# Bucket histogram rebuilt as a two-digit outer-product count on TensorE, with its scratch overlaid on the shared room buffer

A Trainium2 kernel in raw Bass, reviewed for correctness before it was run.

## The reference

~~~python
import numpy as np
import jax
import jax.numpy as jnp
def _softmax(x, axis=-1):
    return jax.nn.softmax(x, axis=axis)
def _gelu(x):
    return jax.nn.gelu(x, approximate=True)
def _silu(x):
    return jax.nn.silu(x)
def _sigmoid(x):
    return jax.nn.sigmoid(x)
def _layernorm(x, axis=-1, eps=1e-05):
    m = jnp.mean(x, axis=axis, keepdims=True)
    v = jnp.var(x, axis=axis, keepdims=True)
    return (x - m) / jnp.sqrt(v + eps)
def _scatter_add(tgt, idx, src, axis=0):
    return tgt.at[idx].add(src)
def _segment_sum(src, seg, n):
    return jax.ops.segment_sum(src, seg, n)
kernel_name = 'mk_rec_standalone_d1_rec_r8_c1280c'
def setup_inputs(seed: int=0):
    np.random.seed(seed)
    _w = jnp.asarray
    def _rec_inputs():
        import jax
        import jax.numpy as jnp
        _rk = jax.random.key(seed)
        r_users = jax.random.randint(jax.random.fold_in(_rk, 1), (1024,), 72, 99964, jnp.int32)
        r_items = jax.random.randint(jax.random.fold_in(_rk, 2), (1024,), 69, 199973, jnp.int32)
        return (r_users, r_items)
    r_users, r_items = _rec_inputs()
    def _L0_rec_setup():
        import jax, jax.numpy as jnp
        import numpy as np
        N_USERS = 12500
        N_ITEMS = 25000
        N_NODES = N_USERS + N_ITEMS
        NNZ = 375000
        DIM = 64
        LM_DIM = 64
        M_PHI = 1000
        N_LAYERS = 3
        SELECTED_K = 1000
        BATCH = 1024
        def _l2norm(x, eps=1e-12):
            return x / jnp.maximum(jnp.linalg.norm(x, axis=1, keepdims=True), eps)
        def _spmm(rows, cols, vals, x):
            return jax.ops.segment_sum(vals[:, None] * x[cols], rows, num_segments=N_NODES)
        key = jax.random.key(seed)
        ks = jax.random.split(key, 12)
        users = jax.random.randint(ks[0], (BATCH,), 0, N_USERS, dtype=jnp.int32)
        items = jax.random.randint(ks[1], (BATCH,), 0, N_ITEMS, dtype=jnp.int32)
        user_emb = 0.1 * jax.random.normal(ks[2], (N_USERS, DIM), jnp.float32)
        item_emb = 0.1 * jax.random.normal(ks[3], (N_ITEMS, DIM), jnp.float32)
        rows = jax.random.randint(ks[4], (NNZ,), 0, N_NODES, dtype=jnp.int32)
        cols = jax.random.randint(ks[5], (NNZ,), 0, N_NODES, dtype=jnp.int32)
        vals = jax.random.uniform(ks[6], (NNZ,), jnp.float32) * 0.1
        phi3 = jax.random.normal(ks[7], (N_USERS, DIM), jnp.float32) * 0.05
        phi4 = jax.random.normal(ks[8], (DIM, M_PHI), jnp.float32) * 0.05
        phi2 = jax.random.normal(ks[9], (N_USERS, M_PHI), jnp.float32) * 0.05
        user_lm_T = _l2norm(jax.random.normal(ks[10], (M_PHI, LM_DIM), jnp.float32))
        item_lm = _l2norm(jax.random.normal(ks[11], (N_ITEMS, LM_DIM), jnp.float32))
        return {'users': users, 'items': items, 'user_emb': user_emb, 'item_emb': item_emb, 'rows': rows, 'cols': cols, 'vals': vals, 'phi3': phi3, 'phi4': phi4, 'phi2': phi2, 'user_lm_T': user_lm_T, 'item_lm': item_lm}
    _L0_rec_all = _L0_rec_setup()
    _L0_rec_in = {k: v for k, v in _L0_rec_all.items() if k in ('user_emb', 'item_emb', 'rows', 'cols', 'vals', 'phi3', 'phi4', 'phi2', 'user_lm_T', 'item_lm')}
    del _L0_rec_all
    return {'r_users': r_users, 'r_items': r_items, 'L0_rec_user_emb': _L0_rec_in['user_emb'], 'L0_rec_item_emb': _L0_rec_in['item_emb'], 'L0_rec_rows': _L0_rec_in['rows'], 'L0_rec_cols': _L0_rec_in['cols'], 'L0_rec_vals': _L0_rec_in['vals'], 'L0_rec_phi3': _L0_rec_in['phi3'], 'L0_rec_phi4': _L0_rec_in['phi4'], 'L0_rec_phi2': _L0_rec_in['phi2'], 'L0_rec_user_lm_T': _L0_rec_in['user_lm_T'], 'L0_rec_item_lm': _L0_rec_in['item_lm']}
def reference(r_users, r_items, L0_rec_user_emb, L0_rec_item_emb, L0_rec_rows, L0_rec_cols, L0_rec_vals, L0_rec_phi3, L0_rec_phi4, L0_rec_phi2, L0_rec_user_lm_T, L0_rec_item_lm):
    import jax
    import jax.numpy as jnp
    def _L0_rec_ref(users, items, user_emb, item_emb, rows, cols, vals, phi3, phi4, phi2, user_lm_T, item_lm):
        import jax, jax.numpy as jnp
        import numpy as np
        N_USERS = 12500
        N_ITEMS = 25000
        N_NODES = N_USERS + N_ITEMS
        NNZ = 375000
        DIM = 64
        LM_DIM = 64
        M_PHI = 1000
        N_LAYERS = 3
        SELECTED_K = 1000
        BATCH = 1024
        def _l2norm(x, eps=1e-12):
            return x / jnp.maximum(jnp.linalg.norm(x, axis=1, keepdims=True), eps)
        def _spmm(rows, cols, vals, x):
            return jax.ops.segment_sum(vals[:, None] * x[cols], rows, num_segments=N_NODES)
        all_emb = jnp.concatenate([user_emb, item_emb], axis=0)
        acc = all_emb
        e = all_emb
        for _ in range(N_LAYERS):
            e = _spmm(rows, cols, vals, e)
            acc = acc + e
        light_out = acc / (N_LAYERS + 1)
        users_id_emb = light_out[:N_USERS]
        items_id_emb = light_out[N_USERS:]
        k = SELECTED_K
        phi1 = phi3 @ phi4
        ulm_t = user_lm_T[:k]
        user_lm = 0.1 * (phi1[:, :k] @ ulm_t) + 0.9 * (phi2[:, :k] @ ulm_t)
        gamma_id = jnp.sum(users_id_emb[users] * items_id_emb[items], axis=1)
        gamma_lm = jnp.sum(user_lm[users] * item_lm[items], axis=1)
        return 0.5 * gamma_id + gamma_lm
    y = _L0_rec_ref(r_users, r_items, L0_rec_user_emb, L0_rec_item_emb, L0_rec_rows, L0_rec_cols, L0_rec_vals, L0_rec_phi3, L0_rec_phi4, L0_rec_phi2, L0_rec_user_lm_T, L0_rec_item_lm)
    return y
_drawn_inputs = setup_inputs
def setup_inputs(seed=0):
    import zlib
    import numpy as np
    out = dict(_drawn_inputs(seed))
    spreads = {}
    factors = {'L0_rec_user_emb': 5.663,
     'L0_rec_item_emb': 4.475,
     'L0_rec_vals': 8.0,
     'L0_rec_phi3': 3.19,
     'L0_rec_phi4': 5.081}
    for name, (base, spread) in spreads.items():
        noise = np.random.default_rng([zlib.crc32(name.encode()), seed]).standard_normal(out[name].shape)
        drawn = base * np.exp(spread * noise) if base else spread * noise
        out[name] = jnp.asarray(drawn.astype(out[name].dtype))
    for name, factor in factors.items():
        out[name] = (out[name] * factor).astype(out[name].dtype)
    return out
~~~

## The kernel before

This version passed the check below.

Parts that the change does not touch are left out, as marked.

~~~python
import numpy as np
import concourse.bass as bass
from concourse import mybir
from contextlib import ExitStack
def rec_kernel(nc, r_users, r_items, user_emb, item_emb, rows, cols, vals, phi3, phi4, phi2, user_lm_T,
               item_lm, out):
    f32, f16, i32, i16 = mybir.dt.float32, mybir.dt.float16, mybir.dt.int32, mybir.dt.int16
    ALU = mybir.AluOpType
    ACT = mybir.ActivationFunctionType
    AX = mybir.AxisListType
    P = 128
    N_USERS, DIM = user_emb.shape
    N_ITEMS = item_emb.shape[0]
    N_NODES = N_USERS + N_ITEMS
    NNZ = rows.shape[0]
    BATCH = r_users.shape[0]
    M_PHI = phi2.shape[1]
    LAYERS = 3
    BLOCKS = -(-N_NODES // P)
    BUCKETS = BLOCKS + 1
    STREAMS = 5
    FULL = NNZ // P
    TAIL = NNZ - FULL * P
    SCOLS = -(-(FULL + 1) // (2 * STREAMS)) * 2
    COLS = SCOLS * STREAMS
    SBODIES = SCOLS // 2
    HALF = 8
    SETS = -(-((COLS * P + BUCKETS * P) // P) // (4 * HALF)) * 2
    CHUNKS = SETS * 2 * HALF
    LOOK_BODIES = SETS // 2
    BODIES = CHUNKS // (2 * HALF)
    MAPCOLS = -(-CHUNKS // P)
    GROUPS = BATCH // P
    SLOTS = 2 * GROUPS
    KT = 8
    CREDIT = 1
    KS = M_PHI // KT
    tables = [nc.dram_tensor(f"table{l}", (P * BUCKETS, DIM), f32, kind="Internal").ap() for l in range(LAYERS)]
    sorted_dram = nc.dram_tensor("sorted_edges", (P * CHUNKS, 3), f32, kind="Internal").ap()
    first_dram = nc.dram_tensor("chunk_first_node", (MAPCOLS * P,), f16, kind="Internal").ap()
    nodes_dram = nc.dram_tensor("batch_nodes", (P * SLOTS,), f32, kind="Internal").ap()
    ctx = ExitStack()
    with ctx:
        def sb(name, shape, dt=f32):
            return ctx.enter_context(nc.sbuf_tensor(name, shape, dt))
        def pb(name, shape, dt=f32):
            return ctx.enter_context(nc.psum_tensor(name, shape, dt))
        def sem(name):
            return ctx.enter_context(nc.semaphore(name))
        acc = sb("acc", [P, (BUCKETS + HALF - 1) * DIM])
        raw_rows = acc[:, 0:COLS].bitcast(i32)
        raw_cols = acc[:, COLS:2 * COLS].bitcast(i32)
        raw_vals = acc[:, 2 * COLS:3 * COLS]
        scratch_i = acc[:, 3 * COLS:4 * COLS].bitcast(i32)
        hi = acc[:, 4 * COLS:5 * COLS]
        rec = sb("rec", [P, COLS, 3])
        rec_s = rec[:, :, :].rearrange("p (s c) f -> p s c f", s=STREAMS)
        srt = sb("srt", [P, CHUNKS, 3])
        phi2_g = srt[:, :, :].rearrange("p c f -> p (c f)")[:, 0:GROUPS * M_PHI].rearrange("p (g m) -> p g m", g=GROUPS)
        def carver(flat):
            at = [0]
            def carve(shape, dt=f32):
                width = int(np.prod(shape[1:]))
                words = width if dt in (f32, i32) else -(-width // 2)
                part = flat[0:shape[0], at[0]:at[0] + words]
                at[0] += words
                assert at[0] <= flat.shape[1]
                if dt != f32:
# ... lines 69 to 71 left out
                names = "abc"[:len(shape) - 1]
                return part.rearrange(f"p ({' '.join(names)}) -> p {' '.join(names)}", **dict(zip(names, shape[1:])))
            return carve
        after_sort = carver(rec[:, :, :].rearrange("p c f -> p (c f)"))
        after_layers = carver(acc[:, :])
        room = sb("room", [P, 5 * P * HALF + 256])
        for_sort = carver(room[:, :])
        for_layers = carver(room[:, :])
        KB = 3
        BP = BUCKETS // KB
        TS = 8
        TW = CHUNKS // TS
        iota_i = sb("iota_i", [P, BUCKETS], i32)
        iota_b = sb("iota_b", [P, BUCKETS], f16)
        iota_r = sb("iota_r", [P, P])
        tmap_i = sb("tmap_i", [P, MAPCOLS], i32)
        tmap = sb("tmap", [P, MAPCOLS])
        ident = sb("ident", [P, P])
        assert CHUNKS % 8 == 0 and BUCKETS % 3 == 0
        ident_h = sb("ident_h", [P, P], f16)
        ones = sb("ones", [P, P], f16)
        below = sb("below", [P, P], f16)
        rest = sb("rest", [P, P], f16)
        onehot = for_sort([P, 2, STREAMS, BUCKETS], f16)
        picked = for_sort([P, BUCKETS])
        pos = sb("pos", [P, 2, STREAMS])
        pos_i = sb("pos_i", [P, 2, STREAMS], i32)
# ... lines 99 to 103 left out
        base = for_sort([P, STREAMS + 1, BUCKETS])
        cnt = for_sort([P, BUCKETS])
        cnt_i = for_sort([P, BUCKETS], i32)
        nch_i = for_sort([P, BUCKETS], i32)
        nch = for_sort([P, BUCKETS])
        ends = for_sort([P, BUCKETS])
        zero_b = for_sort([P, BUCKETS])
        blk = sb("blk", [P, MAPCOLS])
        first_16 = sb("first_16", [P, MAPCOLS], f16)
        ahead = sb("ahead", [1, CHUNKS], i16)
        first_d = acc[:, 0:CHUNKS]
        window = sb("window", [1, CHUNKS // HALF], i32)
        first = sb("first", [P, CHUNKS], f16)
        zero_h = sb("zero_h", [P, P], f16)
        zero_w = sb("zero_w", [P, HALF * DIM], f16)
        val = sb("val", [P, 2, HALF])
        part_node_i = sb("part_node_i", [P, KB], i32)
        part_node = sb("part_node", [P, KB])
        wantedT = sb("wantedT", [BP, KB, P], f16)
        wanted_at = sb("wanted_at", [P, CHUNKS], f16)
        low = sb("low", [P, 2, HALF])
        flags = sb("flags", [P, CHUNKS], f16)
        wanted = sb("wanted", [P, BUCKETS], f16)
        wanted_8 = sb("wanted_8", [P, 2, HALF], f16)
        look_low = sb("look_low", [P, 2, HALF])
        look = for_layers([P, 2, HALF, P], f16)
        lookT = for_layers([P, 2, HALF, P], f16)
        row_base = sb("row_base", [P, 1])
# ... lines 132 to 178 left out
        banks = [pb(f"bank{i}", [P, 512]) for i in range(8)]
        count = [banks[s][:, 0:BUCKETS] for s in range(STREAMS)]
        s_load = sem("s_load")
        s_tab0 = sem("s_tab0")
        s_batch = sem("s_batch")
        s_lmw = sem("s_lmw")
        s_const = sem("s_const")
        s_vconst = sem("s_vconst")
        s_tail = sem("s_tail")
        s_prep = sem("s_prep")
        s_records = sem("s_records")
        s_ridx = sem("s_ridx")
        s_lmg = sem("s_lmg")
        s_hoh = [sem(f"s_hoh{h}") for h in range(2)]
        s_hused = [sem(f"s_hused{h}") for h in range(2)]
        s_zsrt = sem("s_zsrt")
        s_base = sem("s_base")
        s_roh = [sem(f"s_roh{h}") for h in range(2)]
        s_rank = [sem(f"s_rank{h}") for h in range(2)]
        s_read = [sem(f"s_read{h}") for h in range(2)]
        s_rused = [sem(f"s_rused{h}") for h in range(2)]
        s_recs = [sem(f"s_recs{h}") for h in range(2)]
        s_pos = [sem(f"s_pos{h}") for h in range(2)]
        s_pc = sem("s_pc")
        s_scat = [sem(f"s_scat{h}") for h in range(2)]
        s_mapo = sem("s_mapo")
        s_map = sem("s_map")
# ... lines 206 to 254 left out
        UR = N_USERS - U0 * P
        I0 = P - UR
        IB = (N_ITEMS - I0) // P
        IR = N_ITEMS - I0 - IB * P
        @block.sync
        def _(sp):
            sp.wait_ge(s_tail, 3)
            for raw, dram in ((raw_rows, rows), (raw_cols, cols), (raw_vals, vals)):
                sp.dma_start(raw[:, 0:FULL], dram[0:FULL * P].rearrange("(p n) -> p n", p=P)).then_inc(s_load, 16)
                sp.dma_start(raw[0:TAIL, FULL:FULL + 1], dram[FULL * P:NNZ].rearrange("(p n) -> p n", n=1)).then_inc(s_load, 16)
            sp.dma_start(r_i[:, 0, :], r_users.rearrange("(p g) -> p g", g=GROUPS)).then_inc(s_batch, 16)
            sp.dma_start(r_i[:, 1, :], r_items.rearrange("(p g) -> p g", g=GROUPS)).then_inc(s_batch, 16)
# ... lines 267 to 282 left out
            sp.wait_ge(s_map, 16)
            sp.dma_start(first[:, :], first_dram[0:CHUNKS].partition_broadcast(P)).then_inc(s_map, 16)
            for h in range(2):
                sp.wait_ge(s_scat[h], 16 * STREAMS * SBODIES)
            sp.wait_ge(s_tab0, 112)
            sp.dma_start(srt[:, :, :].rearrange("p c f -> p (c f)"),
                         sorted_dram.rearrange("(p c) f -> p (c f)", p=P)).then_inc(s_srt, 16)
            for l in range(LAYERS - 1):
                sp.wait_ge(s_add, CREDIT + 2 * BODIES * (l + 1))
                sp.dma_start(tables[l + 1].rearrange("(p b) d -> p (b d)", p=P), acc[:, 0:BUCKETS * DIM]).then_inc(s_tab, 16)
            sp.dma_start(phi4_sb, phi4).then_inc(s_lmw, 16)
            sp.dma_start(ulm, user_lm_T.rearrange("(c k) d -> k c d", k=KS)).then_inc(s_lmw, 16)
# ... lines 295 to 298 left out
            sp.dma_start(out.rearrange("(p g) -> p g", g=GROUPS), result[:, :]).then_inc(s_out, 16)
            sp.wait_ge(s_out, 16)
        @block.gpsimd
        def _(pool):
            pool.iota(iota_i[:, :], pattern=[[1, BUCKETS]], base=0, channel_multiplier=0).then_inc(s_const, 1)
            pool.iota(tmap_i[:, :], pattern=[[1, MAPCOLS]], base=0, channel_multiplier=MAPCOLS).then_inc(s_const, 1)
            pool.memset(ones[:, :], 1.0).then_inc(s_const, 1)
            pool.memset(ident[:, :], 0.0).then_inc(s_const, 1)
            pool.iota(row_base_i[:, :], pattern=[[0, 1]], base=0, channel_multiplier=CHUNKS).then_inc(s_const, 1)
            pool.iota(part_node_i[:, :], pattern=[[P * BP, KB]], base=0, channel_multiplier=P).then_inc(s_const, 1)
            pool.memset(zero_h[:, :], 0.0).then_inc(s_const, 1)
            pool.memset(zero_w[:, :], 0.0).then_inc(s_const, 1)
            pool.wait_ge(s_const, 8)
            pool.affine_select(out=ident[:, :], in_=ident[:, :], compare_op=ALU.not_equal, fill=1.0,
                               base=0, pattern=[[-1, P]], channel_multiplier=1).then_inc(s_const, 1)
            pool.affine_select(out=below[:, :], in_=ones[:, :], compare_op=ALU.is_gt, fill=0.0,
                               base=0, pattern=[[1, P]], channel_multiplier=-1).then_inc(s_const, 1)
            pool.affine_select(out=rest[:, :], in_=ones[:, :], compare_op=ALU.is_ge, fill=0.0,
                               base=0, pattern=[[-1, P]], channel_multiplier=1).then_inc(s_const, 1)
            pool.wait_ge(s_zsrt, 16)
            with pool.Fori(0, SBODIES) as i:
                for h in range(2):
                    pool.wait_ge(s_recs[h], i + 1)
                    pool.wait_ge(s_pos[h], i + 1)
                    pool.nop(nofuse=True)
                    for s in range(STREAMS):
                        pool.indirect_dma_start(sorted_dram, bass.IndirectOffsetOnAxis(pos_out[:, h, s:s + 1], 0),
                                                rec_out[:, h, s, :], None).then_inc(s_scat[h], 16)
            pool.wait_ge(s_tab0, 112)
            for l in range(LAYERS - 1):
# ... lines 329 to 344 left out
            for l in range(LAYERS):
                for side in range(2):
                    for g in range(GROUPS):
                        pool.indirect_dma_start(tabs_g[:, l, side * GROUPS + g, :], None, tables[l],
                                                bass.IndirectOffsetOnAxis(t_idx[:, side, g:g + 1], 0)).then_inc(s_light, 16)
            pool.wait_ge(s_rounds, 1)
            turns = pool.value_load(rounds_i[0:1, 0:1], min_val=1, max_val=CHUNKS // 8)
            def find(r, b):
                pool.wait_ge(s_at, r + 1)
                pool.nop(nofuse=True)
                for j in range(8):
                    pool.indirect_dma_start(found[:, b, j, :], None, sorted_dram,
                                            bass.IndirectOffsetOnAxis(at_i[:, j:j + 1], 0)).then_inc(s_found, 16)
                pool.wait_ge(s_src, r + 1)
                pool.nop(nofuse=True)
                for j in range(8):
                    pool.indirect_dma_start(source[:, b, j, :], None, tables[LAYERS - 1],
                                            bass.IndirectOffsetOnAxis(src_i[:, b, j:j + 1], 0)).then_inc(s_source[b], 16)
            with pool.Fori(0, turns) as r:
                for b in range(2):
                    find(r * 2 + b, b)
        @block.scalar
        def _(act):
            act.wait_ge(s_records, 1)
            def stage_records(i, h, first):
                if not first:
                    act.wait_ge(s_scat[h], i * (16 * STREAMS))
                act.activation(rec_out[:, h, :, :], rec_s[:, :, bass.ds(i * 2 + h, 1), :].rearrange("p s c f -> p s (c f)"), ACT.Copy)\
                   .then_inc(s_recs[h], 1)
# ... lines 374 to 379 left out
            def stage_indices(l, k, h):
                act.wait_ge(s_prod[l][h], k + 1)
                here = bass.ds(k * (2 * HALF) + h * HALF, HALF)
                act.activation(idx[:, h, :], srt[:, here, 2], ACT.Copy).then_inc(s_idx[l][h], 1)
                act.activation(val[:, h, :], srt[:, here, 1], ACT.Copy).then_inc(s_val[l][h], 1)
            def turned(q):
                for b in range(2):
# ... lines 387 to 395 left out
            act.wait_ge(s_wT, 1)
            act.activation(wantedT[:, :, :].rearrange("b c r -> b (c r)"), banks[7][0:BP, :].bitcast(f16)[:, 0:KB * P], ACT.Copy).then_inc(s_wTc, 1)
            for n in range(TS):
                act.wait_ge(s_expanded, n + 1)
                act.activation(wanted_at[:, n * TW:(n + 1) * TW], banks[5 + n % 2][:, 0:TW], ACT.Copy).then_inc(s_wat, 1)
            for l in range(LAYERS - 1):
                stage_indices(l, 0, 0)
                stage_indices(l, 0, 1)
                if l == 0:
# ... lines 405 to 408 left out
                    turned(1)
                    with act.Fori(1, LOOK_BODIES) as k:
                        for h in range(2):
                            stage_indices(l, k + 1, h)
                            flagged(k * 2 + (h - 1))
                            turned(k * 2 + h)
                    flagged(SETS - 1)
                with act.Fori(LOOK_BODIES if l == 0 else 0, BODIES - 1) as k:
                    for h in range(2):
                        stage_indices(l, k + 1, h)
        @block.tensor
        def _(pe):
            pe.wait_ge(s_const, 11)
            for q in range(SLOTS):
                pe.wait_ge(s_mark, q + 1)
                pe.matmul(banks[5][:, 0:BUCKETS], mark_lo[:, q % 2, :], onehot[:, 0, q % 2, :], start=(q == 0), stop=(q == SLOTS - 1))\
                  .then_inc(s_marked, 1)
            def histogram(i, h, first):
                pe.wait_ge(s_hoh[h], i + 1)
                for s in range(STREAMS):
                    last = pe.matmul(count[s], ones[:, :], onehot[:, h, s, :], start=first, stop=False, skip_group_check=True)
                last.then_inc(s_hused[h], 1)
            histogram(0, 0, True)
            histogram(0, 1, False)
            with pe.Fori(1, SBODIES) as i:
                for h in range(2):
                    histogram(i, h, False)
            pe.wait_ge(s_base, 1)
            for s in range(STREAMS):
                pe.matmul(count[s], ident[:, :], base[:, s, :], start=True, stop=False, skip_group_check=True)
            with pe.Fori(0, SBODIES) as i:
                for h in range(2):
                    pe.wait_ge(s_roh[h], i + 1)
                    for s in range(STREAMS):
                        pe.matmul(count[s], below[:, :], onehot[:, h, s, :], start=False, stop=False, skip_group_check=True)\
                          .then_inc(s_rank[h], 1)
                    for s in range(STREAMS):
                        pe.wait_ge(s_read[h], i * STREAMS + s + 1)
                        last = pe.matmul(count[s], rest[:, :], onehot[:, h, s, :], start=False, stop=False, skip_group_check=True)
                    last.then_inc(s_rused[h], 1)
            zeros_h = zero_w[:, :]
            def products(l, k, h):
# ... lines 451 to 457 left out
                for j in range(HALF):
                    last = pe.matmul(banks[h][:, bass.ds(at[j], DIM)], sel[:, h, j, :], got[:, h, j, :], start=False, stop=(j == HALF - 1), skip_group_check=True)
                last.then_inc(s_prod[l][h], 1)
            def turn_over(q):
                for b in range(2):
                    pe.wait_ge(s_look[b], q + 1)
                    for j in range(HALF):
                        last = pe.transpose(banks[2 + b][:, :].bitcast(f16)[:, j * P:(j + 1) * P], look[:, b, j, :], ident_h[:, :])
                    last.then_inc(s_turned[b], 1)
            def ask(q):
                for b in range(2):
                    pe.wait_ge(s_lookT[b], q + 1)
                    pe.wait_ge(s_flag[b], q + 1)
                    for j in range(HALF):
                        last = pe.matmul(banks[4 + b][:, j:j + 1], lookT[:, b, j, :], wanted_8[:, b, j:j + 1], start=True, stop=True)
                    last.then_inc(s_asked[b], 1)
            pe.wait_ge(s_wanted, 1)
            for c in range(KB):
                last = pe.transpose(banks[7][0:BP, :].bitcast(f16)[:, c * P:(c + 1) * P], wanted[:, c * BP:(c + 1) * BP], ident_h[:, :])
            last.then_inc(s_wT, 1)
            pe.wait_ge(s_wTc, 1)
            for n in range(TS):
# ... lines 480 to 482 left out
                for c in range(KB):
                    last = pe.matmul(banks[5 + n % 2][:, 0:TW], wantedT[:, c, :], bucket_is[0:BP, n % 2, c, :], start=(c == 0), stop=(c == KB - 1))
                last.then_inc(s_expanded, 1)
            pe.wait_ge(s_wat, TS)
            pe.wait_ge(s_windows, 1)
# ... lines 488 to 516 left out
            def spread(r, b):
                pe.wait_ge(s_source[b], r * (16 * 8) + 16 * 8)
                for j in range(8):
                    pe.wait_ge(s_match[j % 2], r * 8 + (b * 4 + j // 2 + 1))
                    for q in range(SLOTS):
                        last = pe.matmul(banks[6 + q // GROUPS][:, (q % GROUPS) * DIM:(q % GROUPS + 1) * DIM],
                                         match[:, j % 2, q * P:(q + 1) * P], source[:, b, j, :], start=False, stop=False, skip_group_check=True)
                    last.then_inc(s_matched[j % 2], 1)
            with pe.Fori(0, turns) as r:
                for b in range(2):
                    spread(r, b)
            pe.wait_ge(s_lmw, 32)
            for c in range(KT):
                last = pe.transpose(banks[2][0:KS, c * DIM:(c + 1) * DIM], phi4_sb[:, c * KS:(c + 1) * KS], ident[0:DIM, 0:DIM])
            last.then_inc(s_lm, 1)
            pe.wait_ge(s_lmc, 1)
            for c in range(KT):
                last = pe.matmul(banks[3][0:DIM, 0:DIM], phi4T[:, c, :], ulm[:, c, :], start=(c == 0), stop=(c == KT - 1))
            last.then_inc(s_lm, 1)
            pe.wait_ge(s_lmg, 16 * 3 * GROUPS)
            pe.wait_ge(s_lmc, 3)
# ... lines 538 to 551 left out
        def _(dve):
            steps = [0]
            def step(ins):
                steps[0] += 1
                ins.then_inc(s_prep, 1)
                dve.wait_ge(s_prep, steps[0])
            dve.memset(raw_rows[:, FULL:COLS], BLOCKS * P).then_inc(s_tail, 1)
            dve.memset(raw_cols[:, FULL:COLS], 0).then_inc(s_tail, 1)
            dve.memset(raw_vals[:, FULL:COLS], 0.0).then_inc(s_tail, 1)
            dve.memset(srt[:, :, :], 0.0).then_inc(s_vconst, 1)
            dve.memset(zero_b[:, :], 0.0).then_inc(s_vconst, 1)
# ... lines 563 to 569 left out
            for side, size in ((0, N_USERS), (1, N_ITEMS)):
                rstep(dve.tensor_copy(r_f[:, side, :], r_i[:, side, :]))
                rstep(dve.tensor_scalar(r_neg[:, side, :], r_f[:, side, :], 0.0, float(size), ALU.is_lt, ALU.mult))
                rstep(dve.tensor_tensor(r_c[:, side, :], r_f[:, side, :], r_neg[:, side, :], ALU.add))
                rstep(dve.tensor_scalar(r_f[:, side, :], r_c[:, side, :], 0.0, float(size - 1), ALU.max, ALU.min))
                rstep(dve.tensor_copy(r_idx[:, side, :], r_f[:, side, :]))
                rstep(dve.tensor_scalar(n_f[:, side, :], r_f[:, side, :], float(N_USERS * side), None, ALU.add))
                rstep(dve.tensor_copy(n_i[:, side, :], n_f[:, side, :]))
            rstep(dve.tensor_scalar(n_lo[:, :, :], n_i[:, :, :], P - 1, None, ALU.bitwise_and))
            rstep(dve.tensor_scalar(n_hi[:, :, :], n_i[:, :, :], 7, None, ALU.arith_shift_right))
            rstep(dve.scalar_tensor_tensor(t_idx[:, :, :], n_lo[:, :, :], float(BUCKETS), n_hi[:, :, :], ALU.mult, ALU.add))
            rstep(dve.tensor_copy(n_lo_f[:, :, :], n_lo[:, :, :]))
            rstep(dve.tensor_copy(n_hi_f[:, :, :], n_hi[:, :, :]))
            dve.sem_inc(s_ridx, 1)
            dve.sem_inc(s_nf, 1)
            dve.wait_ge(s_const, 11)
            step(dve.tensor_copy(iota_b[:, :], iota_i[:, :]))
            step(dve.tensor_copy(iota_r[:, :], iota_i[:, 0:P]))
            step(dve.tensor_copy(tmap[:, :], tmap_i[:, :]))
            step(dve.tensor_copy(row_base[:, :], row_base_i[:, :]))
            step(dve.tensor_copy(part_node[:, :], part_node_i[:, :]))
            step(dve.tensor_copy(ident_h[:, :], ident[:, :]))
            for q in range(SLOTS):
                side, g = q // GROUPS, q % GROUPS
                if q >= 2:
                    dve.wait_ge(s_marked, q - 1)
                dve.tensor_scalar(mark_lo[:, q % 2, :], iota_b[:, 0:P], n_lo_f[:, side, g:g + 1], None, ALU.is_equal)
                dve.tensor_scalar(onehot[:, 0, q % 2, :], iota_b[:, :], n_hi_f[:, side, g:g + 1], None, ALU.is_equal).then_inc(s_mark, 1)
            dve.wait_ge(s_marked, SLOTS)
            step(dve.tensor_scalar(wanted[:, :], banks[5][:, 0:BUCKETS], 0.0, None, ALU.is_gt))
            dve.sem_inc(s_wanted, 1)
            dve.wait_ge(s_load, 96)
            step(dve.tensor_scalar(scratch_i, raw_rows, 7, None, ALU.arith_shift_right))
            step(dve.tensor_copy(hi, scratch_i))
            def one_hots(i, h, into):
                for s in range(STREAMS):
                    last = dve.tensor_scalar(onehot[:, h, s, :], iota_b[:, :], hi[:, bass.ds(i * 2 + (h + s * SCOLS), 1)], None, ALU.is_equal)
                last.then_inc(into[h], 1)
            for h in range(2):
                one_hots(0, h, s_hoh)
            with dve.Fori(1, SBODIES) as i:
                for h in range(2):
                    dve.wait_ge(s_hused[h], i)
                    one_hots(i, h, s_hoh)
            step(dve.tensor_copy(rec[:, :, 0], raw_rows))
            step(dve.tensor_scalar(scratch_i, raw_cols, P - 1, None, ALU.bitwise_and))
            step(dve.tensor_scalar(raw_rows, raw_cols, 7, None, ALU.arith_shift_right))
            step(dve.scalar_tensor_tensor(rec[:, :, 2], scratch_i, float(BUCKETS), raw_rows, ALU.mult, ALU.add))
            step(dve.tensor_copy(rec[:, :, 1], raw_vals))
            dve.sem_inc(s_records, 1)
            for h in range(2):
                dve.wait_ge(s_hused[h], SBODIES)
            step(dve.tensor_copy(base[:, 1, :], count[0]))
            for s in range(1, STREAMS):
                step(dve.tensor_tensor(base[:, s + 1, :], base[:, s, :], count[s], ALU.add))
            step(dve.tensor_scalar(cnt_i[:, :], base[:, STREAMS, :], float(P - 1), None, ALU.add))
            step(dve.tensor_scalar(nch_i[:, :], cnt_i[:, :], 7, None, ALU.arith_shift_right))
            step(dve.tensor_scalar(nch[:, :], nch_i[:, :], 1.0, None, ALU.max))
            step(dve.tensor_tensor_scan(ends[:, :], nch[:, :], zero_b[:, :], 0.0, ALU.add, ALU.add))
            step(dve.tensor_tensor(cnt[:, :], ends[:, :], nch[:, :], ALU.subtract))
            step(dve.tensor_scalar(base[:, 0, :], cnt[:, :], float(P), None, ALU.mult))
            for s in range(1, STREAMS):
                step(dve.tensor_tensor(base[:, s, :], base[:, s, :], base[:, 0, :], ALU.add))
            dve.sem_inc(s_base, 1)
            for j in range(MAPCOLS):
# ... lines 635 to 637 left out
            pchain = [0]
            def places(i, h, first, nth):
                for s in range(STREAMS):
                    dve.wait_ge(s_rank[h], i * STREAMS + s + 1)
                    if s:
                        dve.wait_ge(s_read[h], i * STREAMS + s)
                    dve.scalar_tensor_tensor(picked[:, :], iota_b[:, :], hi[:, bass.ds(i * 2 + (h + s * SCOLS), 1)], count[s],
                                             ALU.is_equal, ALU.mult, accum_out=pos[:, h, s:s + 1]).then_inc(s_read[h], 1)
                dve.wait_ge(s_read[h], i * STREAMS + STREAMS)
                dve.tensor_copy(pos_i[:, h, :], pos[:, h, :]).then_inc(s_pc, 1)
                dve.wait_ge(s_pc, nth * 3 + 1)
                dve.tensor_scalar(pos_lo[:, h, :], pos_i[:, h, :], P - 1, None, ALU.bitwise_and).then_inc(s_pc, 1)
                dve.tensor_scalar(pos_hi[:, h, :], pos_i[:, h, :], 7, None, ALU.arith_shift_right).then_inc(s_pc, 1)
                dve.wait_ge(s_pc, nth * 3 + 3)
                if not first:
                    dve.wait_ge(s_scat[h], i * (16 * STREAMS))
                dve.scalar_tensor_tensor(pos_out[:, h, :], pos_lo[:, h, :], float(CHUNKS), pos_hi[:, h, :], ALU.mult, ALU.add)\
                   .then_inc(s_pos[h], 1)
            one_hots(0, 0, s_roh)
            one_hots(0, 1, s_roh)
            places(0, 0, True, 0)
            dve.wait_ge(s_rused[0], 1)
            one_hots(1, 0, s_roh)
            places(0, 1, True, 1)
            dve.wait_ge(s_rused[1], 1)
            one_hots(1, 1, s_roh)
            places(1, 0, False, 2)
            with dve.Fori(2, SBODIES) as i:
                dve.wait_ge(s_rused[0], i)
                one_hots(i, 0, s_roh)
                places(i - 1, 1, False, i * 2 - 1)
                dve.wait_ge(s_rused[1], i)
# ... lines 670 to 672 left out
            def selectors(l, k, h):
                dve.wait_ge(s_prod[l][h], k + 1)
                here = bass.ds(k * (2 * HALF) + h * HALF, HALF)
                dve.tensor_tensor(low[:, h, :], srt[:, here, 0], first[:, here], ALU.subtract).then_inc(s_low, 1)
                dve.wait_ge(s_val[l][h], k + 1)
                dve.wait_ge(s_low, k * 2 + (2 * BODIES * l + h + 1))
                for j in range(HALF):
                    last = dve.tensor_scalar(sel[:, h, j, :], iota_r[:, :], low[:, h, j:j + 1], val[:, h, j:j + 1], ALU.is_equal, ALU.mult)
                last.then_inc(s_sel[l][h], 1)
            def add_products(l, k, h):
                at = dve.value_load(window[0:1, bass.ds(k * 2 + h, 1)], min_val=0, max_val=(BUCKETS - 1) * DIM)
                dve.wait_ge(s_prod[l][h], k + 2)
                dve.wait_ge(s_add, k * 2 + (2 * BODIES * l + h + CREDIT))
                dst = acc[:, bass.ds(at, HALF * DIM)]
                dve.tensor_tensor(dst, dst, banks[h][:, :], ALU.add).then_inc(s_add, 1)
                dve.wait_ge(s_add, k * 2 + (2 * BODIES * l + h + 1 + CREDIT))
                dve.sem_inc(s_free[l][h], 1)
            def look_up(q):
                for b in range(2):
                    here = bass.ds(q * (2 * HALF) + b * HALF, HALF)
                    dve.wait_ge(s_turned[b], q + 1)
                    dve.tensor_tensor(look_low[:, b, :], srt[:, here, 0], first[:, here], ALU.subtract).then_inc(s_llow, 1)
                    dve.wait_ge(s_llow, q * 2 + (b + 1))
                    for j in range(HALF):
                        last = dve.tensor_scalar(look[:, b, j, :], iota_b[:, 0:P], look_low[:, b, j:j + 1], None, ALU.is_equal)
                    last.then_inc(s_look[b], 1)
            dve.wait_ge(s_srt, 16)
            dve.wait_ge(s_map, 32)
            by_half = first[0:1, :].rearrange("p (n j) -> p n j", j=HALF)
            dve.tensor_tensor(first_d[0:1, :].rearrange("p (n j) -> p n j", j=HALF), by_half,
                              by_half[:, :, 0:1].to_broadcast([1, CHUNKS // HALF, HALF]), ALU.subtract).then_inc(s_win, 1)
            dve.wait_ge(s_win, 1)
            dve.tensor_scalar(ahead[:, :], first_d[0:1, :], DIM / P, None, ALU.mult).then_inc(s_win, 1)
            dve.tensor_scalar(window[:, :], by_half[:, :, 0], DIM / P, None, ALU.mult).then_inc(s_win, 1)
            dve.wait_ge(s_win, 3)
            dve.sem_inc(s_windows, 1)
            for h in range(2):
                dve.wait_ge(s_rused[h], SBODIES)
            for n in range(TS):
                if n >= 2:
                    dve.wait_ge(s_expanded, n - 1)
                for c in range(KB):
                    last = dve.tensor_scalar(bucket_is[0:BP, n % 2, c, :], first[0:BP, n * TW:(n + 1) * TW], part_node[0:BP, c:c + 1], None, ALU.is_equal)
                last.then_inc(s_expand, 1)
            dve.wait_ge(s_expanded, TS)
            for l in range(LAYERS - 1):
                if l:
                    dve.wait_ge(s_tab, 16 * l)
                dve.memset(acc[:, :], 0.0).then_inc(s_zacc, 1)
                for h in range(2):
                    dve.sem_inc(s_free[l][h], 1)
# ... lines 724 to 769 left out
            def pick(r, b):
                STEPS = 5
# ... lines 772 to 774 left out
                dve.wait_ge(s_top, at + 1)
                dve.scalar_tensor_tensor(keys, keys, top[:, 7:8], keys, ALU.is_lt, ALU.mult).then_inc(s_top, 1)
                dve.tensor_scalar(valid[:, b, :], top, 0.0, None, ALU.is_gt).then_inc(s_top, 1)
                dve.tensor_scalar(at_f, top, -1.0, float(CHUNKS), ALU.mult, ALU.add).then_inc(s_top, 1)
                dve.wait_ge(s_top, at + 4)
                dve.tensor_scalar(at_i, at_f, float(CHUNKS - 1), row_base[:, :], ALU.min, ALU.add).then_inc(s_at, 1)
                dve.wait_ge(s_found, r * (2 * 16 * 8) + (b + 1) * 16 * 8)
                dve.tensor_tensor(val8[:, b, :], found[:, b, :, 1], valid[:, b, :], ALU.mult).then_inc(s_top, 1)
                dve.tensor_copy(src_i[:, b, :], found[:, b, :, 2]).then_inc(s_src, 1)
                dve.wait_ge(s_top, at + STEPS)
            def compare(r, b):
                for j in range(8):
                    dve.wait_ge(s_matched[j % 2], r * 8 + (b * 4 + j // 2 + 1))
                    dve.tensor_scalar(match[:, j % 2, :], nodes.rearrange("p q u -> p (q u)"), found[:, b, j, 0:1], val8[:, b, j:j + 1],
                                      ALU.is_equal, ALU.mult).then_inc(s_match[j % 2], 1)
            with dve.Fori(0, turns) as r:
                pick(r, 0)
# ... lines 792 to 798 left out
            dve.wait_ge(s_lm, 2)
            dve.tensor_scalar(w1[:, :], banks[3][0:DIM, 0:DIM], 0.1, None, ALU.mult).then_inc(s_lmc, 1)
            dve.tensor_scalar(ulm9[:, :, :], ulm[:, :, :], 0.9, None, ALU.mult).then_inc(s_lmc, 1)
            for g in range(GROUPS):
                if g:
# ... lines 804 to 809 left out
            dve.tensor_tensor(user_lm[:, :, :].rearrange("p g d -> p (g d)"), banks[0][:, :],
                              ilm_g[:, :, :].rearrange("p g d -> p (g d)"), ALU.mult).then_inc(s_lmc, 1)
            dve.wait_ge(s_lmc, 4)
            dve.tensor_reduce(gamma_lm[:, :], user_lm[:, :, :], AX.X, ALU.add).then_inc(s_lmc, 1)
            dve.wait_ge(s_light, 16 * SLOTS * LAYERS)
            dve.tensor_reduce(light[:, :, :].rearrange("p n d -> p (n d)"), tabs_g.rearrange("p l n d -> p (n d) l"), AX.X, ALU.add).then_inc(s_fold, 1)
            dve.wait_ge(s_fold, 1)
            for side in range(2):
                half = light[:, side * GROUPS:(side + 1) * GROUPS, :].rearrange("p n d -> p (n d)")
                last = dve.tensor_tensor(half, half, banks[6 + side][:, :], ALU.add)
            last.then_inc(s_lmc, 1)
            dve.wait_ge(s_lmc, 6)
            dve.tensor_tensor(user_lm[:, :, :], light[:, 0:GROUPS, :], light[:, GROUPS:2 * GROUPS, :], ALU.mult).then_inc(s_lmc, 1)
            dve.wait_ge(s_lmc, 7)
            dve.tensor_reduce(gamma_id[:, :], user_lm[:, :, :], AX.X, ALU.add).then_inc(s_lmc, 1)
            dve.wait_ge(s_lmc, 8)
            dve.scalar_tensor_tensor(result[:, :], gamma_id[:, :], 0.5 / (LAYERS + 1) ** 2, gamma_lm[:, :], ALU.mult, ALU.add)\
               .then_inc(s_fin, 1)
_INS = ['r_users', 'r_items', 'L0_rec_user_emb', 'L0_rec_item_emb', 'L0_rec_rows', 'L0_rec_cols', 'L0_rec_vals',
        'L0_rec_phi3', 'L0_rec_phi4', 'L0_rec_phi2', 'L0_rec_user_lm_T', 'L0_rec_item_lm']
def kernel(**inputs):
# ... lines 831 to 836 left out
    for name in _INS:
        a = _np.ascontiguousarray(inputs[name])
        arrays[f"in_{name}"] = a
        args.append(nc.dram_tensor(f"in_{name}", a.shape, _mybir.dt.from_np(a.dtype), kind="ExternalInput").ap())
    batch = arrays["in_r_users"].shape[0]
    out = nc.dram_tensor("out_scores", (batch,), _mybir.dt.float32, kind="ExternalOutput").ap()
# ... lines 843 to 846 left out
~~~

## The change

The bucket histogram is to cost far less Vector and Tensor work. Each edge's bucket number is split into a high digit of 19 values and a low digit of 16. Vector builds two narrow one-hots for 42 columns at a time, and TensorE multiplies six column groups per matmul, so that the diagonal blocks hold the joint counts. A mask, a fold and one matmul with ones then spread the counts to all 128 partitions in the layout the old code produced, and the scratch reuses `room` through a third carver.

~~~diff
--- before.py
+++ after.py
@@ -20,9 +20,15 @@
     BUCKETS = BLOCKS + 1
     STREAMS = 5
     FULL = NNZ // P
     TAIL = NNZ - FULL * P
-    SCOLS = -(-(FULL + 1) // (2 * STREAMS)) * 2
+    HC = 16
+    HA = -(-BUCKETS // HC)
+    HG = P // HA
+    SCOLS = -(-(FULL + 1) // (2 * HG * STREAMS)) * 2 * HG
+    HM = next(m for m in range(8, 0, -1) if SCOLS // HG % m == 0)
+    HCOLS = HM * HG
+    HSTEPS = SCOLS // HCOLS
     COLS = SCOLS * STREAMS
     SBODIES = SCOLS // 2
     HALF = 8
     SETS = -(-((COLS * P + BUCKETS * P) // P) // (4 * HALF)) * 2
@@ -52,8 +58,10 @@
         raw_cols = acc[:, COLS:2 * COLS].bitcast(i32)
         raw_vals = acc[:, 2 * COLS:3 * COLS]
         scratch_i = acc[:, 3 * COLS:4 * COLS].bitcast(i32)
         hi = acc[:, 4 * COLS:5 * COLS]
+        hi_a = acc[:, 5 * COLS:5 * COLS + COLS // 2].bitcast(f16)
+        hi_c = acc[:, 5 * COLS + COLS // 2:6 * COLS].bitcast(f16)
         rec = sb("rec", [P, COLS, 3])
         rec_s = rec[:, :, :].rearrange("p (s c) f -> p s c f", s=STREAMS)
         srt = sb("srt", [P, CHUNKS, 3])
         phi2_g = srt[:, :, :].rearrange("p c f -> p (c f)")[:, 0:GROUPS * M_PHI].rearrange("p (g m) -> p g m", g=GROUPS)
@@ -80,8 +88,17 @@
         KB = 3
         BP = BUCKETS // KB
         TS = 8
         TW = CHUNKS // TS
+        for_hist = carver(room[:, :])
+        is_a = for_hist([P, STREAMS, HCOLS, HA], f16)
+        is_c = for_hist([P, STREAMS, HCOLS, HC], f16)
+        folded = for_hist([P, STREAMS, HG, HC])
+        part_of = for_hist([P, STREAMS, HC])
+        spread_c = for_hist([P, 2, HA, HC])
+        own_group = for_hist([P, HG, HC])
+        own_as = for_hist([P, HA, HG])
+        own_a = for_hist([P, HA])
         iota_i = sb("iota_i", [P, BUCKETS], i32)
         iota_b = sb("iota_b", [P, BUCKETS], f16)
         iota_r = sb("iota_r", [P, P])
         tmap_i = sb("tmap_i", [P, MAPCOLS], i32)
@@ -113,8 +130,9 @@
         ahead = sb("ahead", [1, CHUNKS], i16)
         first_d = acc[:, 0:CHUNKS]
         window = sb("window", [1, CHUNKS // HALF], i32)
         first = sb("first", [P, CHUNKS], f16)
+        ones_f = sb("ones_f", [P, P])
         zero_h = sb("zero_h", [P, P], f16)
         zero_w = sb("zero_w", [P, HALF * DIM], f16)
         val = sb("val", [P, 2, HALF])
         part_node_i = sb("part_node_i", [P, KB], i32)
@@ -188,10 +206,14 @@
         s_prep = sem("s_prep")
         s_records = sem("s_records")
         s_ridx = sem("s_ridx")
         s_lmg = sem("s_lmg")
-        s_hoh = [sem(f"s_hoh{h}") for h in range(2)]
-        s_hused = [sem(f"s_hused{h}") for h in range(2)]
+        s_hoh = [sem(f"s_hoh{st}") for st in range(STREAMS)]
+        s_hused = [sem(f"s_hused{st}") for st in range(STREAMS)]
+        s_hfold = sem("s_hfold")
+        s_hspread = sem("s_hspread")
+        s_counted = sem("s_counted")
+        s_ones = sem("s_ones")
         s_zsrt = sem("s_zsrt")
         s_base = sem("s_base")
         s_roh = [sem(f"s_roh{h}") for h in range(2)]
         s_rank = [sem(f"s_rank{h}") for h in range(2)]
@@ -307,9 +329,18 @@
             pool.iota(row_base_i[:, :], pattern=[[0, 1]], base=0, channel_multiplier=CHUNKS).then_inc(s_const, 1)
             pool.iota(part_node_i[:, :], pattern=[[P * BP, KB]], base=0, channel_multiplier=P).then_inc(s_const, 1)
             pool.memset(zero_h[:, :], 0.0).then_inc(s_const, 1)
             pool.memset(zero_w[:, :], 0.0).then_inc(s_const, 1)
-            pool.wait_ge(s_const, 8)
+            pool.memset(own_group[:, :, :], 1.0).then_inc(s_const, 1)
+            pool.memset(own_as[:, :, :], 0.0).then_inc(s_const, 1)
+            pool.wait_ge(s_const, 10)
+            pool.affine_select(out=own_group[:, :, :], in_=own_group[:, :, :], compare_op=ALU.is_ge, fill=0.0,
+                               base=0, pattern=[[-HA, HG], [0, HC]], channel_multiplier=1).then_inc(s_const, 1)
+            pool.affine_select(out=own_as[:, :, :], in_=own_as[:, :, :], compare_op=ALU.not_equal, fill=1.0,
+                               base=0, pattern=[[-1, HA], [-HA, HG]], channel_multiplier=1).then_inc(s_const, 1)
+            pool.wait_ge(s_const, 12)
+            pool.affine_select(out=own_group[:, :, :], in_=own_group[:, :, :], compare_op=ALU.is_ge, fill=0.0,
+                               base=HA - 1, pattern=[[HA, HG], [0, HC]], channel_multiplier=-1).then_inc(s_const, 1)
             pool.affine_select(out=ident[:, :], in_=ident[:, :], compare_op=ALU.not_equal, fill=1.0,
                                base=0, pattern=[[-1, P]], channel_multiplier=1).then_inc(s_const, 1)
             pool.affine_select(out=below[:, :], in_=ones[:, :], compare_op=ALU.is_gt, fill=0.0,
                                base=0, pattern=[[1, P]], channel_multiplier=-1).then_inc(s_const, 1)
@@ -417,23 +448,29 @@
                     for h in range(2):
                         stage_indices(l, k + 1, h)
         @block.tensor
         def _(pe):
-            pe.wait_ge(s_const, 11)
+            pe.wait_ge(s_const, 16)
             for q in range(SLOTS):
                 pe.wait_ge(s_mark, q + 1)
                 pe.matmul(banks[5][:, 0:BUCKETS], mark_lo[:, q % 2, :], onehot[:, 0, q % 2, :], start=(q == 0), stop=(q == SLOTS - 1))\
                   .then_inc(s_marked, 1)
-            def histogram(i, h, first):
-                pe.wait_ge(s_hoh[h], i + 1)
-                for s in range(STREAMS):
-                    last = pe.matmul(count[s], ones[:, :], onehot[:, h, s, :], start=first, stop=False, skip_group_check=True)
-                last.then_inc(s_hused[h], 1)
-            histogram(0, 0, True)
-            histogram(0, 1, False)
-            with pe.Fori(1, SBODIES) as i:
-                for h in range(2):
-                    histogram(i, h, False)
+            HR = HG * HA
+            for st in range(STREAMS):
+                pe.matmul(banks[st][0:HR, 0:HG * HC], zero_h[:, 0:HR], zero_w[:, 0:HG * HC], start=True, stop=False, skip_group_check=True)
+            with pe.Fori(0, HSTEPS) as i:
+                for st in range(STREAMS):
+                    pe.wait_ge(s_hoh[st], i + 1)
+                    for m in range(HM):
+                        part = slice(m * HG, (m + 1) * HG)
+                        last = pe.matmul(banks[st][0:HR, 0:HG * HC], is_a[:, st, part, :].rearrange("p g a -> p (g a)"),
+                                         is_c[:, st, part, :].rearrange("p g c -> p (g c)"), start=False, stop=False, skip_group_check=True)
+                    last.then_inc(s_hused[st], 1)
+            pe.wait_ge(s_ones, 1)
+            for st in range(STREAMS):
+                pe.wait_ge(s_hspread, st + 1)
+                pe.matmul(banks[st][:, 0:HA * HC], ones_f[0:HR, :], spread_c[0:HR, st % 2, :, :].rearrange("p a c -> p (a c)"), start=True, stop=True)\
+                  .then_inc(s_counted, 1)
             pe.wait_ge(s_base, 1)
             for s in range(STREAMS):
                 pe.matmul(count[s], ident[:, :], base[:, s, :], start=True, stop=False, skip_group_check=True)
             with pe.Fori(0, SBODIES) as i:
@@ -581,9 +618,9 @@
             rstep(dve.tensor_copy(n_lo_f[:, :, :], n_lo[:, :, :]))
             rstep(dve.tensor_copy(n_hi_f[:, :, :], n_hi[:, :, :]))
             dve.sem_inc(s_ridx, 1)
             dve.sem_inc(s_nf, 1)
-            dve.wait_ge(s_const, 11)
+            dve.wait_ge(s_const, 16)
             step(dve.tensor_copy(iota_b[:, :], iota_i[:, :]))
             step(dve.tensor_copy(iota_r[:, :], iota_i[:, 0:P]))
             step(dve.tensor_copy(tmap[:, :], tmap_i[:, :]))
             step(dve.tensor_copy(row_base[:, :], row_base_i[:, :]))
@@ -604,22 +641,46 @@
             def one_hots(i, h, into):
                 for s in range(STREAMS):
                     last = dve.tensor_scalar(onehot[:, h, s, :], iota_b[:, :], hi[:, bass.ds(i * 2 + (h + s * SCOLS), 1)], None, ALU.is_equal)
                 last.then_inc(into[h], 1)
-            for h in range(2):
-                one_hots(0, h, s_hoh)
-            with dve.Fori(1, SBODIES) as i:
-                for h in range(2):
-                    dve.wait_ge(s_hused[h], i)
-                    one_hots(i, h, s_hoh)
+            step(dve.tensor_scalar(scratch_i, raw_rows, 7 + HC.bit_length() - 1, None, ALU.arith_shift_right))
+            step(dve.tensor_copy(hi_a, scratch_i))
+            step(dve.tensor_scalar(scratch_i, raw_rows, 7, HC - 1, ALU.arith_shift_right, ALU.bitwise_and))
+            step(dve.tensor_copy(hi_c, scratch_i))
+            step(dve.memset(ones_f[:, :], 1.0))
+            step(dve.tensor_reduce(own_a[:, :], own_as[:, :, :], AX.X, ALU.add))
+            dve.sem_inc(s_ones, 1)
+            def histogram(i, st):
+                here = bass.ds(i * HCOLS + st * SCOLS, HCOLS)
+                for out_, values, n in ((is_a, hi_a, HA), (is_c, hi_c, HC)):
+                    last = dve.tensor_tensor(out_[:, st, :, :], iota_b[:, 0:n].unsqueeze(1).to_broadcast([P, HCOLS, n]),
+                                             values[:, here].unsqueeze(2).to_broadcast([P, HCOLS, n]), ALU.is_equal)
+                last.then_inc(s_hoh[st], 1)
+            for st in range(STREAMS):
+                histogram(0, st)
+            with dve.Fori(1, HSTEPS) as i:
+                for st in range(STREAMS):
+                    dve.wait_ge(s_hused[st], i)
+                    histogram(i, st)
             step(dve.tensor_copy(rec[:, :, 0], raw_rows))
             step(dve.tensor_scalar(scratch_i, raw_cols, P - 1, None, ALU.bitwise_and))
             step(dve.tensor_scalar(raw_rows, raw_cols, 7, None, ALU.arith_shift_right))
             step(dve.scalar_tensor_tensor(rec[:, :, 2], scratch_i, float(BUCKETS), raw_rows, ALU.mult, ALU.add))
             step(dve.tensor_copy(rec[:, :, 1], raw_vals))
             dve.sem_inc(s_records, 1)
-            for h in range(2):
-                dve.wait_ge(s_hused[h], SBODIES)
+            HR = HG * HA
+            for st in range(STREAMS):
+                dve.wait_ge(s_hused[st], HSTEPS)
+                dve.tensor_tensor(folded[0:HR, st, :, :], banks[st][0:HR, 0:HG * HC].rearrange("p (g c) -> p g c", c=HC), own_group[0:HR, :, :], ALU.mult)\
+                   .then_inc(s_hfold, 1)
+                dve.wait_ge(s_hfold, 2 * st + 1)
+                dve.tensor_reduce(part_of[0:HR, st, :], folded[0:HR, st, :, :].rearrange("p g c -> p c g"), AX.X, ALU.add).then_inc(s_hfold, 1)
+                dve.wait_ge(s_hfold, 2 * st + 2)
+                if st >= 2:
+                    dve.wait_ge(s_counted, st - 1)
+                dve.tensor_tensor(spread_c[0:HR, st % 2, :, :], part_of[0:HR, st, :].unsqueeze(1).to_broadcast([HR, HA, HC]),
+                                  own_a[0:HR, :].unsqueeze(2).to_broadcast([HR, HA, HC]), ALU.mult).then_inc(s_hspread, 1)
+            dve.wait_ge(s_counted, STREAMS)
             step(dve.tensor_copy(base[:, 1, :], count[0]))
             for s in range(1, STREAMS):
                 step(dve.tensor_tensor(base[:, s + 1, :], base[:, s, :], count[s], ALU.add))
             step(dve.tensor_scalar(cnt_i[:, :], base[:, STREAMS, :], float(P - 1), None, ALU.add))
@@ -652,8 +713,10 @@
                 if not first:
                     dve.wait_ge(s_scat[h], i * (16 * STREAMS))
                 dve.scalar_tensor_tensor(pos_out[:, h, :], pos_lo[:, h, :], float(CHUNKS), pos_hi[:, h, :], ALU.mult, ALU.add)\
                    .then_inc(s_pos[h], 1)
+            for st in range(STREAMS):
+                dve.wait_ge(s_hused[st], HSTEPS)
             one_hots(0, 0, s_roh)
             one_hots(0, 1, s_roh)
             places(0, 0, True, 0)
             dve.wait_ge(s_rused[0], 1)
~~~

## The check

The check is the build for the chip, then a run in the instruction-level simulator with its race detector on. The run must end, and the outputs must be finite and agree with the reference within bounds. The ways it can end:

A. it passes
B. a data race: two accesses to the same memory (SBUF, PSUM or DRAM) that nothing orders, a PSUM bank conflict among them
C. a semaphore race: a wait that different increments can meet, or an increment or clear that is not ordered with a wait and can change what the wait sees
D. deadlock or hang: instructions wait on each other for ever, whether the build finds the cycle, the simulator stops, or the run times out
E. NaN or inf turns up in an output or on the way
F. wrong values: finite, but they differ from the reference by more than the check allows
G. a read of memory that was never written or still holds another tile's data, or an access out of bounds
H. the build refuses the kernel: no space, an operand or instruction that the hardware rules do not allow, or a check of the builder such as low-precision accumulation
I. the chip stops the program with an error

## The review, before the run

Sizes: BUCKETS = 294, HA = 19, HG = 6, SCOLS = 588, HM = 7, HCOLS = 42, HSTEPS = 14, COLS = 2940, SBODIES = 294, CHUNKS = 3264, TW = 408, HR = 114.

**The `room` overlay (highest risk).** `for_sort` and `for_hist` both start at word 0 of the 5376-word `room`.

- `for_sort`, from the visible lines: `onehot` 0–1470, `picked` to 1764, `base` to 3528, `cnt` to 3822, `cnt_i` to 4116, `nch_i` to 4410, `nch` to 4704, `ends` to 4998, `zero_b` 4998–5292.
- `for_hist`: `is_a` 0–1995, `is_c` to 3675, `folded` to 4155, `part_of` to 4235, `spread_c` to 4843, `own_group` to 4939, `own_as` 4939–5053, `own_a` 5053–5072.

The carver's assert passes, since 5072 is below 5376. Most overlaps are separated in time: `base`, `cnt`, `nch` and `ends` are written only after `dve.wait_ge(s_counted, STREAMS)`. By then PE has read `is_a`, `is_c` and `spread_c`.

`zero_b` is different. It is filled at the very start by `dve.memset(zero_b[:, :], 0.0).then_inc(s_vconst, 1)` and must stay zero until `tensor_tensor_scan(ends, nch, zero_b, ...)`, after the histogram. Words 4998–5053 are also written by `pool.memset(own_as[:, :, :], 0.0)` and by the `affine_select` on `own_as`.

Pool waits only on its own `s_const` there. DVE reaches `dve.wait_ge(s_const, 16)` long after its memset. Nothing shown orders the two engines, so this is a write-write race at the start of the run.

Either order also gives bad values. If Pool writes last, ones remain in `zero_b`; if DVE writes last, the group mask is partly erased. `own_a` then lands in `zero_b` words 55–73 regardless, so the scan adds stray ones that differ by partition.

The five hidden lines before `base` could shift `zero_b` by at most 84 words. A shift of 74 or more would clear every overlap. A shift of 55 to 73 would leave only the `own_a` clobber, which is wrong values. `pos` and `pos_i` beside them use `sb`, so a shift of zero is most likely.

**Semaphore counts.**
- `s_const`: 8 + 2 = 10, two selects make 12, four more make 16. The visible PE and DVE waits are 16.
- `s_hoh[st]`: 1 + 13 = 14 increments; PE waits `i + 1` up to 14.
- `s_hused[st]`: 14 increments; DVE waits `i` for 1 to 13, then HSTEPS.
- `s_hfold`: two per stream, matching `2 * st + 1` and `2 * st + 2`.
- `s_hspread` and `s_counted`: five each. The two-deep `spread_c` is guarded by `st - 1`.

No cycle was found.

**PSUM.** The zero matmul with `start=True` clears and sets the written bits over 114 × 96 before accumulation, consistent with the Trainium skill's "PSUM — Partial Sum Buffer" page. PE overwrites bank `st` only after `s_hspread`, which follows the DVE read. Other traffic is in other banks. The final output is 304 fp32 columns, within one bank.

**Layout and numerics.** Shift 11 gives bucket // 16, and shift 7 with mask 15 gives the low digit. `own_group` keeps 19g ≤ p ≤ 19g + 18. `own_as` marks p = a + 19g. Digits and one-hots are exact in fp16, and counts are exact in fp32. The padding bucket 293 maps to a = 18, c = 5.

**Space.** `hi_a` and `hi_c` end at 17640 of 19264 words in `acc`. Worst-case chunks are 2940 + 294 = 3234, below 3264. SBUF grows by roughly 1.3 KB per partition, including `ones_f`; hidden allocations leave some build risk. TW = 408 fits a bank.

**Least trusted place:** the tail of the `for_hist` carve, where `own_as` and `own_a` lie over the live `zero_b`.

Chances: A 9%, B 66%, C 2%, D 2%, E 1%, F 12%, G 2%, H 5%, I 1%.

Forecast: B.

## The result

The version failed with a data race.

~~~text
RaceCondition: Single-core race (core 0)
WRITE(room) without proper synchronization with prior op WRITE(room) which is DVE instruction #5, but this WRITE is only synchronized with DVE instructions through #0.
Prior Instruction I-2824 : DVE Memset out=[dt.float32@room_set+4998:[[5376, 128], [1, 294]]] mode=Const constant=0  update:S[s_vconst]++1
Current Instruction I-103 :  PL Memset out=[dt.float32@room_set+4939:[[5376, 128], [1, 114]]] mode=Const constant=0  update:S[s_const]++1
~~~

## The repair

A later version passed the same check. Against the failing version:

~~~diff
--- before.py
+++ after.py
@@ -118,19 +118,19 @@
         pos_out = sb("pos_out", [P, 2, STREAMS], i32)
         rec_out = sb("rec_out", [P, 2, STREAMS, 3])
         bucket_is = onehot[:, :, :, :].rearrange("p a s b -> p (a s b)")[:, 0:2 * KB * TW].rearrange("p (a c t) -> p a c t", a=2, c=KB)
         base = for_sort([P, STREAMS + 1, BUCKETS])
         cnt = for_sort([P, BUCKETS])
         cnt_i = for_sort([P, BUCKETS], i32)
         nch_i = for_sort([P, BUCKETS], i32)
         nch = for_sort([P, BUCKETS])
         ends = for_sort([P, BUCKETS])
-        zero_b = for_sort([P, BUCKETS])
+        zero_b = sb("zero_b", [P, BUCKETS])
         blk = sb("blk", [P, MAPCOLS])
         first_16 = sb("first_16", [P, MAPCOLS], f16)
         ahead = sb("ahead", [1, CHUNKS], i16)
         first_d = acc[:, 0:CHUNKS]
         window = sb("window", [1, CHUNKS // HALF], i32)
         first = sb("first", [P, CHUNKS], f16)
         ones_f = sb("ones_f", [P, P])
         zero_h = sb("zero_h", [P, P], f16)
         zero_w = sb("zero_w", [P, HALF * DIM], f16)
~~~

## Why

The fault is a lifetime overlap made by a second view of one buffer. `for_hist = carver(room[:, :])` starts again at word 0 of `room`, where `for_sort` already lays out its own tiles. For most tiles the two layouts are live at different times. `zero_b` is the exception.

`zero_b = for_sort([P, BUCKETS])` occupies words 4998 to 5292 of `room`. The tool message confirms this with `room_set+4998` and 294 elements, so the lines left out before `base` do not shift it. In `for_hist`, `own_as` has 19 × 6 = 114 words. It starts at 4939, as the message also prints, and ends at 5053. The two share words 4998 to 5052. `own_a` follows at 5053 to 5072, also inside `zero_b`.

The writers are on different engines. DVE opens with three memsets of the raw tails, then `srt`, then `dve.memset(zero_b[:, :], 0.0).then_inc(s_vconst, 1)`. That is the fifth instruction, the message's `DVE instruction #5`. Pool runs `pool.memset(own_as[:, :, :], 0.0).then_inc(s_const, 1)` after its own constants. Up to that point the printed Pool code waits on nothing, so it is synchronized with DVE only `through #0`. The detector reports the two writes as unordered.

The write order is only part of the damage. `zero_b` has to hold zeros until `tensor_tensor_scan(ends, nch, zero_b, ...)`, which comes after the whole histogram.

- If Pool's writes land last, words 0 to 54 of `zero_b` hold the tail of the `own_as` mask, including its ones.
- If DVE's memset lands last, that tail of `own_as` is erased. `own_a` then loses the high digits from about 9 upward.
- In either order, `step(dve.tensor_reduce(own_a[:, :], own_as[:, :, :], AX.X, ALU.add))` overwrites words 55 to 73 of `zero_b`. This happens in DVE's own program order, behind `step` waits that cover DVE's earlier memset, so a race report need not name it. With an intact mask, each of partitions 0 to 113 gets a stray one there.

A wait of Pool on DVE's memset would therefore address the reported pair and still leave `zero_b` non-zero at the scan (not run).

The repair changes one line: `zero_b = sb("zero_b", [P, BUCKETS])`. The buffer gets its own SBUF storage, so the shared bytes no longer exist. This removes the reported race and the silent `own_a` overwrite together, so it is a cure and not a silencing.

With `zero_b` gone, `for_sort` ends at 4998. Of the `for_sort` tiles, `own_as` and `own_group` now overlap only `ends`, and `spread_c`, at 4235 to 4843, overlaps `nch_i`, `nch` and `ends`. All of those are first written after `dve.wait_ge(s_counted, STREAMS)`. By then DVE has finished with the masks and PE has read `spread_c`. `own_a` lies past the end of `for_sort`.

No other line changed, and the later version passed. The wait counts, the outer-product matmuls and the PSUM use needed no change. The cost is 294 fp32 words, 1176 bytes per partition.

The evidence does not show the wrong values themselves, because the run stopped at the race. It also does not settle which write would have landed last: the message lists DVE's memset as the prior one, but nothing shown orders the two.

## On a chip

Yes, it would do harm: the Trainium skill's "Trainium Architecture — The Big Picture" says engines run in parallel and are ordered only by semaphores, so either Pool's writes to `own_as`, the `affine_select` included, or DVE's memset could land last and corrupt the zeros or the mask. The `own_a` write into `zero_b` follows from the printed DVE order whatever the timing, and would add stray ones to the scan and so to the sort positions. This rests on that page and the code; no chip run is shown.

## The review in hindsight

The review forecast B and named the exact pair. The deciding step was laying both carvers out in words, giving "`zero_b` 4998–5292" and "`own_as` 4939–5053", and then asking of each overlap whether the two tiles are live at different times.

It noticed that `zero_b` is filled at the very start and read only after the histogram, unlike `base`, `cnt`, `nch` and `ends`. It then looked for a wait between Pool and DVE and found that "Pool waits only on its own `s_const` there."

It kept some doubt because lines before `base` were left out, and bounded it at 84 words. The message's `room_set+4998` settles that shift at zero. It also saw that the `own_a` overwrite is a separate, ordered fault, which explains why ordering the memsets alone would not have been enough.

The remark that the zero matmul clears bits "over 114 × 96" is loose. The Trainium skill's "PSUM — Partial Sum Buffer" gives the cleared region as the whole bank in the quadrants written. Nothing in the forecast depended on it.

## What to carry to other kernels

When a new set of scratch tiles is laid over a buffer that another set already uses, write out both layouts in words and give every overlapping tile its first write and last read. Constants filled at the start and read late are live through the middle phases, even when their neighbours in the layout are not. A carver's bounds assert checks only that one layout fits. Once an overlap is found, separate the bytes or, with waits between the engines, the lifetimes: ordering only the two reported writes can leave an ordered overwrite that a race detector need not report.
